# Raw Bass kernel for batch-paired cross-attention plus routed top-4 mixture-of-experts FFN, with hand-written semaphores on all five engines

A Trainium2 kernel in raw Bass, reviewed for correctness before it was run.

## The reference

~~~python
import numpy as np
import jax
import jax.numpy as jnp
def _softmax(x, axis=-1):
    return jax.nn.softmax(x, axis=axis)
def _gelu(x):
    return jax.nn.gelu(x, approximate=True)
def _silu(x):
    return jax.nn.silu(x)
def _sigmoid(x):
    return jax.nn.sigmoid(x)
def _layernorm(x, axis=-1, eps=1e-05):
    m = jnp.mean(x, axis=axis, keepdims=True)
    v = jnp.var(x, axis=axis, keepdims=True)
    return (x - m) / jnp.sqrt(v + eps)
def _scatter_add(tgt, idx, src, axis=0):
    return tgt.at[idx].add(src)
def _segment_sum(src, seg, n):
    return jax.ops.segment_sum(src, seg, n)
kernel_name = 'mk_xattn_ffn_d1_seqx_r8_bac557'
def setup_inputs(seed: int=0):
    np.random.seed(seed)
    _w = jnp.asarray
    def _rec_inputs():
        import jax
        import jax.numpy as jnp
        _rk = jax.random.key(seed)
        x = -7.109e-05 + 0.9999 * jax.random.normal(jax.random.fold_in(_rk, 1), (16, 56, 512), jnp.float32)
        _lenS = 56 - jax.random.randint(jax.random.fold_in(_rk, 7), (16,), 0, max(1, 56 // 4) + 1, jnp.int32)
        _lenS2 = 1500 - jax.random.randint(jax.random.fold_in(_rk, 8), (16,), 0, max(1, 1500 // 4) + 1, jnp.int32)
        _ctx_4096P = jax.random.normal(jax.random.fold_in(_rk, 11), (16, 16, 512), jnp.float32)
        _ctx_4096c = jax.random.dirichlet(jax.random.fold_in(_rk, 511), 0.3 * jnp.ones((16,), jnp.float32), (16, 1500))
        _ctx_4096t = jnp.einsum('bsk,bkd->bsd', _ctx_4096c, _ctx_4096P)
        _ctx_4096t = _ctx_4096t * jax.lax.rsqrt(jnp.mean(jnp.square(_ctx_4096t)) + 1e-12) * 0.953939
        ctx_4096 = -2.6191e-05 + 0.999952 * (_ctx_4096t + 0.3 * jax.random.normal(jax.random.fold_in(_rk, 611), (16, 1500, 512), jnp.float32))
        return (x, ctx_4096)
    x, ctx_4096 = _rec_inputs()
    def _L0_xattn_setup():
        import jax, jax.numpy as jnp
        import numpy as np
        TEXT_DIM = 512
        FEATURE_DIM = 512
        def _xavier_uniform(key, shape):
            fan_in, fan_out = (shape[1], shape[0])
            limit = float(np.sqrt(6.0 / (fan_in + fan_out)))
            return jax.random.uniform(key, shape, jnp.float32, -limit, limit)
        key = jax.random.key(seed)
        k1, k2, k3, k4 = jax.random.split(key, 4)
        text = jax.random.normal(k1, (8, 256, TEXT_DIM), jnp.float32)
        features = jax.random.normal(k2, (8, 72, FEATURE_DIM), jnp.float32)
        Wq = _xavier_uniform(k3, (FEATURE_DIM, TEXT_DIM))
        bq = jnp.zeros((FEATURE_DIM,), jnp.float32)
        Wk = _xavier_uniform(k4, (FEATURE_DIM, FEATURE_DIM))
        bk = jnp.zeros((FEATURE_DIM,), jnp.float32)
        return {'text': text, 'features': features, 'Wq': Wq, 'bq': bq, 'Wk': Wk, 'bk': bk}
    _L0_xattn_all = _L0_xattn_setup()
    _L0_xattn_in = {k: v for k, v in _L0_xattn_all.items() if k in ('Wq', 'bq', 'Wk', 'bk')}
    del _L0_xattn_all
    def _L0_ffn_setup():
        import jax, jax.numpy as jnp
        import numpy as np
        H = 512
        I = 256
        E = 16
        TOPK = 4
        SI = 256
        key = jax.random.key(seed)
        ks = jax.random.split(key, 9)
        s = 0.02
        return {'hidden_states': jax.random.normal(ks[0], (2, 256, H), dtype=jnp.float32), 'gate_w': jax.random.normal(ks[1], (E, H), dtype=jnp.float32) * s, 'bias': jnp.zeros((E,), dtype=jnp.float32), 'Wg': jax.random.normal(ks[2], (E, I, H), dtype=jnp.float32) * s, 'Wu': jax.random.normal(ks[3], (E, I, H), dtype=jnp.float32) * s, 'Wd': jax.random.normal(ks[4], (E, H, I), dtype=jnp.float32) * s, 'Sg': jax.random.normal(ks[5], (SI, H), dtype=jnp.float32) * s, 'Su': jax.random.normal(ks[6], (SI, H), dtype=jnp.float32) * s, 'Sd': jax.random.normal(ks[7], (H, SI), dtype=jnp.float32) * s}
    _L0_ffn_all = _L0_ffn_setup()
    _L0_ffn_in = {k: v for k, v in _L0_ffn_all.items() if k in ('gate_w', 'bias', 'Wg', 'Wu', 'Wd', 'Sg', 'Su', 'Sd')}
    del _L0_ffn_all
    return {'x': x, 'ctx_4096': ctx_4096, 'L0_xattn_Wq': _L0_xattn_in['Wq'], 'L0_xattn_bq': _L0_xattn_in['bq'], 'L0_xattn_Wk': _L0_xattn_in['Wk'], 'L0_xattn_bk': _L0_xattn_in['bk'], 'L0_ffn_gate_w': _L0_ffn_in['gate_w'], 'L0_ffn_bias': _L0_ffn_in['bias'], 'L0_ffn_Wg': _L0_ffn_in['Wg'], 'L0_ffn_Wu': _L0_ffn_in['Wu'], 'L0_ffn_Wd': _L0_ffn_in['Wd'], 'L0_ffn_Sg': _L0_ffn_in['Sg'], 'L0_ffn_Su': _L0_ffn_in['Su'], 'L0_ffn_Sd': _L0_ffn_in['Sd']}
def reference(x, ctx_4096, L0_xattn_Wq, L0_xattn_bq, L0_xattn_Wk, L0_xattn_bk, L0_ffn_gate_w, L0_ffn_bias, L0_ffn_Wg, L0_ffn_Wu, L0_ffn_Wd, L0_ffn_Sg, L0_ffn_Su, L0_ffn_Sd):
    import jax
    import jax.numpy as jnp
    def _L0_xattn_ref(text, features, Wq, bq, Wk, bk):
        import jax, jax.numpy as jnp
        import numpy as np
        TEXT_DIM = 512
        FEATURE_DIM = 512
        def _xavier_uniform(key, shape):
            fan_in, fan_out = (shape[1], shape[0])
            limit = float(np.sqrt(6.0 / (fan_in + fan_out)))
            return jax.random.uniform(key, shape, jnp.float32, -limit, limit)
        Q = jnp.einsum('btx,dx->btd', text, Wq) + bq
        K = jnp.einsum('bpx,dx->bpd', features, Wk) + bk
        scale = 1.0 / jnp.sqrt(jnp.asarray(K.shape[-1], K.dtype))
        scores = jnp.einsum('btd,bpd->btp', Q, K) * scale
        attn = jax.nn.softmax(scores, axis=-1)
        attended = jnp.einsum('btp,bpd->btd', attn, features)
        return attended
    def _L0_ffn_ref(hidden_states, gate_w, bias, Wg, Wu, Wd, Sg, Su, Sd):
        import jax, jax.numpy as jnp
        import numpy as np
        H = 512
        I = 256
        E = 16
        TOPK = 4
        SI = 256
        orig_shape = hidden_states.shape
        x = hidden_states.reshape(-1, orig_shape[-1])
        scores = jax.nn.sigmoid(x @ gate_w.T) + bias
        topk_w, topk_idx = jax.lax.top_k(scores, TOPK)
        topk_w = topk_w / (jnp.sum(topk_w, axis=-1, keepdims=True) + 1e-20)
        cw = jnp.sum(jax.nn.one_hot(topk_idx, E, dtype=x.dtype) * topk_w[..., None], axis=1)
        g = jnp.einsum('th,eih->eti', x, Wg)
        u = jnp.einsum('th,eih->eti', x, Wu)
        z = jax.nn.silu(g) * u
        zw = z * cw.T[:, :, None]
        out = jnp.einsum('eti,ehi->th', zw, Wd)
        out = out + jax.nn.silu(x @ Sg.T) * (x @ Su.T) @ Sd.T
        return out.reshape(orig_shape)
    x = x + _L0_xattn_ref(_layernorm(x, axis=-1), ctx_4096, L0_xattn_Wq, L0_xattn_bq, L0_xattn_Wk, L0_xattn_bk)
    x = x + _L0_ffn_ref(_layernorm(x, axis=-1), L0_ffn_gate_w, L0_ffn_bias, L0_ffn_Wg, L0_ffn_Wu, L0_ffn_Wd, L0_ffn_Sg, L0_ffn_Su, L0_ffn_Sd)
    return x
_drawn_inputs = setup_inputs
def setup_inputs(seed=0):
    import zlib
    import numpy as np
    out = dict(_drawn_inputs(seed))
    spreads = {'L0_xattn_bq': (0.0, 0.467), 'L0_xattn_bk': (0.0, 0.8), 'L0_ffn_bias': (0.0, 0.599)}
    factors = {'L0_ffn_gate_w': 4.863, 'L0_ffn_Wg': 3.751, 'L0_ffn_Wu': 3.692, 'L0_ffn_Wd': 3.67}
    for name, (base, spread) in spreads.items():
        noise = np.random.default_rng([zlib.crc32(name.encode()), seed]).standard_normal(out[name].shape)
        drawn = base * np.exp(spread * noise) if base else spread * noise
        out[name] = jnp.asarray(drawn.astype(out[name].dtype))
    for name, factor in factors.items():
        out[name] = (out[name] * factor).astype(out[name].dtype)
    return out
~~~

## The kernel

A first version; none has passed the check yet.

The kernel processes two batches per step. It folds the key projection into the query, so scores come straight from transposed context, then normalises, gates and runs the shared expert in a software pipeline across the engines. Each token is scattered into per-expert lists in DRAM. A plan built on the Vector engine then drives a tile loop that gathers 128 tokens, runs one expert and scatter-adds the weighted rows into the output. Weights of active experts alternate between two slots inside the retired context buffer.

~~~python
import concourse.bass as bass
from concourse import mybir
from contextlib import ExitStack
import numpy as np
BATCH, TEXT, DIM = 16, 56, 512
CTX = 1500
EXPERTS, INNER, TOPK = 16, 256, 4
P = 128
KD = DIM // P
KI = INNER // P
PAIRS = BATCH // 2
HALF = P // 2
PAIR_TOKENS = 2 * TEXT
TOKENS = BATCH * TEXT
ROW_TILE = 125
ROW_TILES = CTX // ROW_TILE
GROUPS = 3
PER_GROUP = ROW_TILES // GROUPS
CHUNKS = 3
CHUNK = CTX // CHUNKS
SPRAY = 112
SCALE = float(DIM) ** -0.5
EPS = 1e-5
REGION = 1024
TILES_MAX = -(-TOKENS // P)
DUMP = EXPERTS * REGION
RING = 8
WFREE = KD * 2 * INNER + KI * DIM
C_ID, C_TRI, C_IOTA, C_REGION = 0, P, 2 * P, 2 * P + EXPERTS
C_VALID = C_REGION + EXPERTS
C_DUMP = C_VALID + 1
C_STEP = C_DUMP + TOPK
C_TOK = C_STEP + 1
C_THR = C_TOK + 1
C_ALL = C_THR + TILES_MAX
class Chain:
    def __init__(self, eng, sem):
        self.eng, self.sem, self.base, self.n = eng, sem, 0, 0
    def mark(self, ins):
        ins.then_inc(self.sem, 1)
        self.n += 1
    def link(self, ins):
        self.mark(ins)
        self.eng.wait_ge(self.sem, self.base + self.n)
    def body(self, start, i, per):
        self.base, self.n = start + i * per, 0
    def now(self):
        return self.base + self.n
def moe_attention_kernel(nc, x, ctx, ctx_t, wq_t, bq, wk, bk, gate_t, gate_b, experts, shared,
                         consts, entry_init, out):
    fp32, bf16 = mybir.dt.float32, mybir.dt.bfloat16
    i32, u32 = mybir.dt.int32, mybir.dt.uint32
    ALU, ACT, AX = mybir.AluOpType, mybir.ActivationFunctionType, mybir.AxisListType
    h_rows = nc.dram_tensor("h_rows", [TOKENS + P, DIM], fp32, kind="Internal").ap()
    entries = nc.dram_tensor("entries", [DUMP + PAIRS * TOPK * P, 2], i32, kind="Internal").ap()
    x_v = x.rearrange("(r b) t d -> b t r d", b=2)
    nat_v = ctx.rearrange("(r b) (p g c) d -> r g p b (c d)", b=2, g=GROUPS, c=PER_GROUP)
    es = ExitStack()
    with es:
        def sb(name, shape, dt=fp32):
            return es.enter_context(nc.sbuf_tensor(name, shape, dt))
        def sem(name):
            return es.enter_context(nc.semaphore(name))
        ctx_cols = sb("ctx_cols", [P, KD * 2 * CTX])
        ctx_rows = sb("ctx_rows", [P, GROUPS, 2, PER_GROUP * DIM])
        xs = sb("xs", [P, PAIRS, DIM])
        wq_sb = sb("wq_sb", [P, KD, DIM])
        wk_sb = sb("wk_sb", [P, KD, DIM])
        shared_sb = sb("shared_sb", [P, WFREE])
        gate_sb = sb("gate_sb", [P, KD, EXPERTS])
        gate_bias = sb("gate_bias", [P, EXPERTS])
        bq_sb = sb("bq_sb", [P, KD])
        bk_sb = sb("bk_sb", [P, KD])
        cst = sb("cst", [P, C_ALL])
        tri = sb("tri", [P, P], bf16)
        ones = sb("ones", [P, P], bf16)
        zero_rows = sb("zero_rows", [P, DIM])
        neg_half = sb("neg_half", [P, 1])
        xn = sb("xn", [P, DIM])
        xn_t = sb("xn_t", [P, KD, P])
        q_t = sb("q_t", [P, KD, P])
        g_t = sb("g_t", [P, KD, P])
        probs = sb("probs", [P, CTX])
        probs_t = sb("probs_t", [P, ROW_TILES * P])
        h = sb("h", [P, DIM])
        h_t = sb("h_t", [P, KD, P])
        acc = sb("acc", [P, DIM])
        expo = sb("expo", [P, KI, P])
        expo1 = sb("expo1", [P, KI, P])
        recip = sb("recip", [P, KI, P])
        gated = sb("gated", [P, KI, P])
        z = sb("z", [P, KI, P])
        stats = sb("stats", [P, 6])
        mean_var = sb("mean_var", [P, 2])
        var_eps = sb("var_eps", [P, 1])
        rstd = sb("rstd", [P, 1])
        row_max = sb("row_max", [P, 1])
        max_c = sb("max_c", [P, 1])
        exp_bias = sb("exp_bias", [P, 1])
        row_sum = sb("row_sum", [P, 1])
        row_inv = sb("row_inv", [P, 1])
        c_sb = sb("c_sb", [P, 1])
        g_exp = sb("g_exp", [P, EXPERTS])
        g_exp1 = sb("g_exp1", [P, EXPERTS])
        g_sig = sb("g_sig", [P, EXPERTS])
        g_score = sb("g_score", [P, EXPERTS])
        top = sb("top", [P, 8])
        top_i = sb("top_i", [P, 8], u32)
        top_f = sb("top_f", [P, TOPK])
        w_sum = sb("w_sum", [P, 1])
        w_inv = sb("w_inv", [P, 1])
        onehot = sb("onehot", [P, TOPK, EXPERTS])
        picked = sb("picked", [P, EXPERTS])
        mask = sb("mask", [P, EXPERTS], bf16)
        base = sb("base", [P, EXPERTS])
        rank = sb("rank", [P, EXPERTS])
        rank_sel = sb("rank_sel", [P, TOPK, EXPERTS])
        place_f = sb("place_f", [P, TOPK])
        place = sb("place", [P, TOPK], i32)
        dump_at = sb("dump_at", [P, TOPK])
        token = sb("token", [P, 1])
        entry = sb("entry", [P, TOPK, 2], i32)
        cnt = sb("cnt", [1, EXPERTS])
        above = sb("above", [1, EXPERTS, TILES_MAX])
        n_tiles = sb("n_tiles", [1, EXPERTS])
        active = sb("active", [1, EXPERTS])
        incl = sb("incl", [1, EXPERTS])
        excl = sb("excl", [1, EXPERTS])
        turn = sb("turn", [1, EXPERTS, EXPERTS])
        turn_on = sb("turn_on", [1, EXPERTS, EXPERTS])
        turn_n = sb("turn_n", [1, EXPERTS, EXPERTS])
        turn_e = sb("turn_e", [1, EXPERTS, EXPERTS])
        plan_f = sb("plan_f", [1, 2 * EXPERTS + 2])
        plan = sb("plan", [1, 2 * EXPERTS + 2], i32)
        ring = sb("ring", [P, RING, 2], i32)
        take_at = sb("take_at", [P, 1], i32)
        add_at = sb("add_at", [P, 1], i32)
        taken = sb("taken", [P, DIM])
        taken_t = sb("taken_t", [P, KD, P])
        y_sb = sb("y_sb", [P, DIM])
        ident = cst[:, C_ID:C_ID + P]
        iota16 = cst[:, C_IOTA:C_IOTA + EXPERTS]
        region = cst[:, C_REGION:C_REGION + EXPERTS]
        valid = cst[:, C_VALID:C_VALID + 1]
        scores = es.enter_context(nc.psum_tensor("scores", [P, CHUNKS, 512], fp32))
        b3, b4, b5, b6, b7 = (es.enter_context(nc.psum_tensor(n, [P, 512], fp32))
                              for n in ("b3", "b4", "b5", "b6", "b7"))
        x_loaded, c_loaded = sem("x_loaded"), sem("c_loaded")
        wq_loaded, wk_loaded, sh_loaded = sem("wq_loaded"), sem("wk_loaded"), sem("sh_loaded")
        cols_loaded = [sem(f"cols_loaded{k}") for k in range(KD)]
        rows_loaded = [sem(f"rows_loaded{g}") for g in range(GROUPS)]
        cols_used, rows_used = sem("cols_used"), sem("rows_used")
        init_ready, init_stored = sem("init_ready"), sem("init_stored")
        var_ready, rstd_ready, xn_ready = sem("var_ready"), sem("rstd_ready"), sem("xn_ready")
        xt_ready, xnt_ready = sem("xt_ready"), sem("xnt_ready")
        q_ready, qt_ready, g_ready, gt_ready, c_read = (sem("q_ready"), sem("qt_ready"), sem("g_ready"),
                                                       sem("gt_ready"), sem("c_read"))
        scores_ready, bias_ready, probs_ready = sem("scores_ready"), sem("bias_ready"), sem("probs_ready")
        pt_ready, ptt_ready, attended_ready = sem("pt_ready"), sem("ptt_ready"), sem("attended_ready")
        x1_ready, h_ready, ht_ready, htt_ready = sem("x1_ready"), sem("h_ready"), sem("ht_ready"), sem("htt_ready")
        gate_ready, gexp_ready, mask_ready = sem("gate_ready"), sem("gexp_ready"), sem("mask_ready")
        rank_ready, rank_read, entries_ready = sem("rank_ready"), sem("rank_read"), sem("entries_ready")
        entries_stored, h_stored, acc_stored = sem("entries_stored"), sem("h_stored"), sem("acc_stored")
        up_ready, expo_ready, z_ready, y_ready, acc_ready = (sem("up_ready"), sem("expo_ready"), sem("z_ready"),
                                                             sem("y_ready"), sem("acc_ready"))
        plan_ready, entry_loaded, entry_free = sem("plan_ready"), sem("entry_loaded"), sem("entry_free")
        expert_loaded = [sem(f"expert_loaded{i}") for i in range(2)]
        expert_used = [sem(f"expert_used{i}") for i in range(2)]
        gathered, taken_used, tt_ready = sem("gathered"), sem("taken_used"), sem("tt_ready")
        ysb_ready, added = sem("ysb_ready"), sem("added")
        waited = sem("waited")
        dve_step, pool_step = sem("dve_step"), sem("pool_step")
        block = es.enter_context(nc.Block())
        def settle(eng):
            eng.sem_inc(waited, 1)
        expert_w = [ctx_cols[:, i * WFREE:(i + 1) * WFREE] for i in range(2)]
        @block.sync
        def _(sp):
            sp.dma_start(cst[:], consts).then_inc(c_loaded, 16)
            for b in range(2):
                sp.dma_start(xs[HALF * b:HALF * b + TEXT, :, :], x_v[b]).then_inc(x_loaded, 16)
            for b in range(2):
                sp.dma_start(xs[HALF * b + TEXT:HALF * (b + 1), :, :], entry_init[1]).then_inc(x_loaded, 16)
            sp.dma_start(wq_sb[:], wq_t).then_inc(wq_loaded, 16)
            sp.dma_start(bq_sb[:], bq).then_inc(wq_loaded, 16)
            sp.dma_start(wk_sb[:], wk).then_inc(wk_loaded, 16)
            sp.dma_start(bk_sb[:], bk).then_inc(wk_loaded, 16)
            def load_cols(r, k):
                sp.dma_start(ctx_cols[:, k * 2 * CTX:(k + 1) * 2 * CTX],
                             ctx_t[bass.ds(r, 1), k, :, :].rearrange("a p n -> (a p) n")).then_inc(cols_loaded[k], 16)
            def load_rows(r, g):
                v = nat_v[bass.ds(r, 1), g, :, :, :].rearrange("a p b n -> (a p) b n")
                sp.dma_start(ctx_rows[0:SPRAY, g, :, :], v[0:SPRAY]).then_inc(rows_loaded[g], 16)
                sp.dma_start(ctx_rows[SPRAY:ROW_TILE, g, :, :], v[SPRAY:ROW_TILE]).then_inc(rows_loaded[g], 16)
            for k in range(KD):
                load_cols(0, k)
            for g in range(GROUPS):
                load_rows(0, g)
            sp.dma_start(gate_sb[:], gate_t).then_inc(sh_loaded, 16)
            sp.dma_start(gate_bias[:], gate_b.to_broadcast([P, EXPERTS])).then_inc(sh_loaded, 16)
            sp.dma_start(shared_sb[:], shared).then_inc(sh_loaded, 16)
            sp.dma_start(entries[0:DUMP, :].rearrange("(p n) c -> p (n c)", p=P), entry_init[0]).then_inc(init_stored, 16)
            sp.wait_ge(init_ready, 1)
            sp.dma_start(h_rows[TOKENS:TOKENS + P, :], zero_rows[:]).then_inc(init_stored, 16)
            sp.dma_start(out[TOKENS:TOKENS + P, :], zero_rows[:]).then_inc(init_stored, 16)
            with sp.Fori(0, PAIRS - 1) as r:
                for k in range(KD):
                    sp.wait_ge(cols_used, r * KD + (k + 1))
                    load_cols(r + 1, k)
                for g in range(GROUPS):
                    sp.wait_ge(rows_used, r * GROUPS + (g + 1))
                    load_rows(r + 1, g)
            sp.wait_ge(cols_used, KD * PAIRS)
            sp.wait_ge(plan_ready, 1)
            sp.wait_ge(entries_stored, PAIRS * TOPK * 16)
            t = sp.alloc_register("sp_tile")
            sp.reg_mov(t, 0)
            with sp.Fori(0, EXPERTS // 2) as turn2:
                for s in range(2):
                    n = sp.value_load(plan[0:1, bass.ds(turn2 * 2 + s, 1)], min_val=0, max_val=TILES_MAX)
                    e = sp.value_load(plan[0:1, bass.ds(turn2 * 2 + (EXPERTS + s), 1)], min_val=0, max_val=EXPERTS - 1)
                    with sp.If(n > 0):
                        sp.wait_ge(expert_used[s], turn2)
                        sp.dma_start(expert_w[s], experts[bass.ds(e, 1), :, :].rearrange("a p n -> (a p) n")
                                     ).then_inc(expert_loaded[s], 16)
                        settle(sp)
                        with sp.Fori(0, n) as j:
                            tv = sp.snap(t, min_val=0, max_val=EXPERTS * TILES_MAX)
                            free, loaded = sp.snap(tv + 1), sp.snap(tv * 16)
                            slot, at = sp.snap(tv % RING), sp.snap((e * (REGION // P) + j) * P)
                            sp.wait_ge(entry_free, free)
                            settle(sp)
                            sp.wait_ge(entry_loaded, loaded)
                            settle(sp)
                            sp.dma_start(ring[:, bass.ds(slot, 1), :].rearrange("p a c -> p (a c)"),
                                         entries[bass.ds(at, P), :]
                                         ).then_inc(entry_loaded, 16)
                            sp.reg_add(t, t, 1)
        @block.gpsimd
        def _(pool):
            nc.gpsimd.memset(neg_half[:], -0.5).then_inc(pool_step, 1)
            nc.gpsimd.memset(zero_rows[:], 0.0).then_inc(init_ready, 1)
            pool.sem_inc(entry_free, RING)
            pool.wait_ge(pool_step, 1)
            def power(i):
                pool.wait_ge(var_ready, i + 1)
                nc.gpsimd.tensor_tensor(rstd[:], var_eps[:], neg_half[:], ALU.pow).then_inc(rstd_ready, 1)
            def scatter(r):
                pool.wait_ge(entries_ready, r + 1)
                settle(pool)
                for k in range(TOPK):
                    nc.gpsimd.indirect_dma_start(
                        entries[:, :], bass.IndirectOffsetOnAxis(ap=place[:, k:k + 1], axis=0),
                        entry[:, k, :], None).then_inc(entries_stored, 16)
            power(0)
            power(1)
            pool.wait_ge(init_stored, 48)
            with pool.Fori(1, PAIRS - 1) as p:
                power(p * 2)
                power(p * 2 + 1)
                scatter(p - 1)
            power(2 * PAIRS - 2)
            scatter(PAIRS - 2)
            power(2 * PAIRS - 1)
            scatter(PAIRS - 1)
            pool.wait_ge(plan_ready, 1)
            lead = pool.value_load(plan[0:1, 2 * EXPERTS + 1:2 * EXPERTS + 2], min_val=TOKENS * TOPK // P - 2,
                                   max_val=TOKENS * TOPK // P + EXPERTS)
            pool.wait_ge(h_stored, PAIRS * 32)
            pool.wait_ge(acc_stored, PAIRS * 32)
            def gather(t):
                pool.wait_ge(entry_loaded, (t + 1) * 16)
                nc.gpsimd.tensor_copy(take_at[:], ring[:, bass.ds(t % RING, 1), 0]).then_inc(pool_step, 1)
            def gather_start(t):
                pool.wait_ge(taken_used, t)
                settle(pool)
                nc.gpsimd.indirect_dma_start(taken[:], None, h_rows[:, :],
                                             bass.IndirectOffsetOnAxis(ap=take_at[:, 0:1], axis=0)
                                             ).then_inc(gathered, 16)
            def add(t):
                pool.wait_ge(added, t * 16)
                settle(pool)
                nc.gpsimd.indirect_dma_start(out[:, :], bass.IndirectOffsetOnAxis(ap=add_at[:, 0:1], axis=0),
                                             y_sb[:], None, compute_op=ALU.add).then_inc(added, 16)
            def add_index(t):
                nc.gpsimd.tensor_copy(add_at[:], ring[:, bass.ds(t % RING, 1), 0]).then_inc(entry_free, 1)
            def take(t):
                pool.wait_ge(gathered, t * 16)
                gather(t)
                pool.wait_ge(pool_step, t + 2)
                gather_start(t)
            def give(t):
                pool.wait_ge(added, t * 16)
                pool.wait_ge(ysb_ready, t + 1)
                add_index(t)
                pool.wait_ge(entry_free, t + (RING + 1))
                add(t)
            take(0)
            take(1)
            with pool.Fori(0, lead) as t:
                take(t + 2)
                give(t)
            pool.wait_ge(gathered, (lead + 2) * 16)
            gather_start(lead + 2)
            give(lead)
            give(lead + 1)
            pool.wait_ge(added, (lead + 2) * 16)
            pool.wait_ge(gathered, (lead + 3) * 16)
        @block.tensor
        def _(pe):
            def transposes(bank, src):
                for k in range(KD):
                    last = nc.tensor.transpose(bank[:, k * P:(k + 1) * P], src[:, k * P:(k + 1) * P], ident)
                return last
            def x_transpose(p, bank):
                pe.wait_ge(xn_ready, p + 1)
                transposes(bank, xn).then_inc(xt_ready, 1)
            def project(p):
                pe.wait_ge(xnt_ready, p + 1)
                for m in range(KD):
                    for k in range(KD):
                        last = nc.tensor.matmul(b6[:, m * P:(m + 1) * P], wq_sb[:, k, m * P:(m + 1) * P],
                                                xn_t[:, k, :], start=(k == 0), stop=(k == KD - 1))
                last.then_inc(q_ready, 1)
                pe.wait_ge(qt_ready, p + 1)
                for m in range(KD):
                    for k in range(KD):
                        last = nc.tensor.matmul(b7[:, m * P:(m + 1) * P], wk_sb[:, k, m * P:(m + 1) * P],
                                                q_t[:, k, :], start=(k == 0), stop=(k == KD - 1))
                last.then_inc(g_ready, 1)
            def project_bias(p):
                for k in range(KD):
                    last = nc.tensor.matmul(b3[:, 32:33], q_t[:, k, :], bk_sb[:, k:k + 1],
                                            start=(k == 0), stop=(k == KD - 1))
                last.then_inc(g_ready, 1)
            def score(p):
                pe.wait_ge(gt_ready, p + 1)
                pe.wait_ge(probs_ready, p)
                for k in range(KD):
                    pe.wait_ge(cols_loaded[k], (p + 1) * 16)
                    for n in range(CHUNKS):
                        for b in range(2):
                            at = (2 * k + b) * CTX + n * CHUNK
                            last = nc.tensor.matmul(scores[HALF * b:HALF * (b + 1), n, 0:CHUNK],
                                                    g_t[:, k, HALF * b:HALF * (b + 1)],
                                                    ctx_cols[:, at:at + CHUNK],
                                                    start=(k == 0), stop=(k == KD - 1))
                    last.then_inc(cols_used, 1)
            def attend(p):
                pe.wait_ge(probs_ready, p + 1)
                for g in range(GROUPS):
                    bank = (b4, b5)[g % 2]
                    if g == 1:
                        pe.wait_ge(rank_read, p)
                    if g == 2:
                        pe.wait_ge(ptt_ready, p * GROUPS + 1)
                    for c in range(PER_GROUP):
                        at = (g * PER_GROUP + c) * ROW_TILE
                        last = nc.tensor.transpose(bank[0:ROW_TILE, c * P:(c + 1) * P],
                                                   probs[:, at:at + ROW_TILE], ident)
                    last.then_inc(pt_ready, 1)
                for g in range(GROUPS):
                    pe.wait_ge(ptt_ready, p * GROUPS + (g + 1))
                    pe.wait_ge(rows_loaded[g], (p + 1) * 32)
                    for c in range(PER_GROUP):
                        for b in range(2):
                            at = (g * PER_GROUP + c) * P + HALF * b
                            first, end = g + c == 0, g * PER_GROUP + c == ROW_TILES - 1
                            last = nc.tensor.matmul(b3[HALF * b:HALF * (b + 1), :],
                                                    probs_t[0:ROW_TILE, at:at + HALF],
                                                    ctx_rows[0:ROW_TILE, g, b, c * DIM:(c + 1) * DIM],
                                                    start=first, stop=end)
                    last.then_inc(rows_used, 1)
            def h_transpose(r):
                pe.wait_ge(h_ready, r + 1)
                transposes(b4, h).then_inc(ht_ready, 1)
            def gate(r):
                pe.wait_ge(htt_ready, r + 1)
                for k in range(KD):
                    last = nc.tensor.matmul(b3[:, 0:EXPERTS], h_t[:, k, :], gate_sb[:, k, :],
                                            start=(k == 0), stop=(k == KD - 1))
                last.then_inc(gate_ready, 1)
            def ranks(r):
                pe.wait_ge(mask_ready, r + 1)
                nc.tensor.matmul(b5[:, 0:EXPERTS], tri[:], mask[:], start=True, stop=True)
                nc.tensor.matmul(b5[:, EXPERTS:2 * EXPERTS], ones[:], mask[:], start=True, stop=True
                                 ).then_inc(rank_ready, 1)
            def up(w, src_t):
                for i in range(KI):
                    bank = (b6, b7)[i]
                    for half in range(2):
                        for k in range(KD):
                            at = (2 * k + half) * INNER + i * P
                            last = nc.tensor.matmul(bank[:, half * P:(half + 1) * P], w[:, at:at + P],
                                                    src_t[:, k, :], start=(k == 0), stop=(k == KD - 1))
                    last.then_inc(up_ready, 1)
            def down(w, uses):
                for i in range(KI):
                    pe.wait_ge(z_ready, uses * KI + (i + 1))
                    at = KD * 2 * INNER + i * DIM
                    last = nc.tensor.matmul(b3[:, :], z[:, i, :], w[:, at:at + DIM],
                                            start=(i == 0), stop=(i == KI - 1))
                last.then_inc(y_ready, 1)
            def shared_expert(r):
                up(shared_sb, h_t)
                down(shared_sb, r)
            pe.wait_ge(c_loaded, 16)
            x_transpose(0, b5)
            pe.wait_ge(wq_loaded, 32)
            pe.wait_ge(wk_loaded, 32)
            project(0)
            project_bias(0)
            score(0)
            x_transpose(1, b5)
            pe.wait_ge(gt_ready, 1)
            project(1)
            pe.wait_ge(c_read, 1)
            project_bias(1)
            pe.wait_ge(sh_loaded, 48)
            pe.wait_ge(c_read, 2)
            attend(0)
            with pe.Fori(1, PAIRS - 1) as p:
                score(p)
                h_transpose(p - 1)
                x_transpose(p + 1, b5)
                gate(p - 1)
                project(p + 1)
                pe.wait_ge(gexp_ready, p)
                project_bias(p + 1)
                ranks(p - 1)
                pe.wait_ge(gt_ready, p + 2)
                pe.wait_ge(c_read, p + 2)
                shared_expert(p - 1)
                pe.wait_ge(acc_ready, p)
                attend(p)
            last_pair = PAIRS - 1
            score(last_pair)
            h_transpose(last_pair - 1)
            gate(last_pair - 1)
            ranks(last_pair - 1)
            pe.wait_ge(gexp_ready, last_pair)
            attend(last_pair)
            up(shared_sb, h_t)
            pe.wait_ge(x1_ready, PAIRS)
            down(shared_sb, last_pair - 1)
            h_transpose(last_pair)
            pe.wait_ge(acc_ready, last_pair)
            gate(last_pair)
            ranks(last_pair)
            pe.wait_ge(gexp_ready, PAIRS)
            shared_expert(last_pair)
            def tile_transpose(t):
                pe.wait_ge(gathered, (t + 1) * 16)
                transposes(b4, taken).then_inc(taken_used, 1)
            pe.wait_ge(plan_ready, 1)
            t = pe.alloc_register("pe_tile")
            pe.reg_mov(t, 0)
            tile_transpose(0)
            with pe.Fori(0, EXPERTS // 2) as turn2:
                for s in range(2):
                    n = pe.value_load(plan[0:1, bass.ds(turn2 * 2 + s, 1)], min_val=0, max_val=TILES_MAX)
                    with pe.If(n > 0):
                        pe.wait_ge(expert_loaded[s], (turn2 + 1) * 16)
                        settle(pe)
                        with pe.Fori(0, n) as j:
                            tv = pe.snap(t, min_val=0, max_val=EXPERTS * TILES_MAX)
                            pe.wait_ge(tt_ready, tv + 1)
                            up(expert_w[s], taken_t)
                            tile_transpose(tv + 1)
                            pe.wait_ge(acc_ready, PAIRS)
                            pe.wait_ge(ysb_ready, tv)
                            down(expert_w[s], tv + PAIRS)
                            pe.reg_add(t, t, 1)
                        pe.wait_ge(y_ready, pe.snap(t, min_val=0, max_val=EXPERTS * TILES_MAX) + PAIRS)
                        pe.sem_inc(expert_used[s], 1)
        @block.scalar
        def _(act):
            def copy_x_t(p, bank):
                act.wait_ge(xt_ready, p + 1)
                nc.scalar.copy(xn_t[:].rearrange("p k n -> p (k n)"), bank[:, :]).then_inc(xnt_ready, 1)
            def copy_g_t(p):
                act.wait_ge(g_ready, 2 * p + 1)
                nc.scalar.copy(g_t[:].rearrange("p k n -> p (k n)"), b7[:, :]).then_inc(gt_ready, 1)
            def softmax(p):
                act.wait_ge(bias_ready, p + 1)
                nc.scalar.activation(probs[:].rearrange("p (n c) -> p n c", n=CHUNKS), scores[:, :, 0:CHUNK],
                                     ACT.Exp, bias=exp_bias[:], scale=SCALE, accum_out=row_sum[:]
                                     ).then_inc(probs_ready, 1)
            def copy_probs_t(p):
                for g in range(GROUPS):
                    act.wait_ge(pt_ready, p * GROUPS + (g + 1))
                    nc.scalar.copy(probs_t[0:ROW_TILE, g * PER_GROUP * P:(g + 1) * PER_GROUP * P],
                                   (b4, b5)[g % 2][0:ROW_TILE, :]).then_inc(ptt_ready, 1)
            def copy_h_t(r):
                act.wait_ge(ht_ready, r + 1)
                nc.scalar.copy(h_t[:].rearrange("p k n -> p (k n)"), b4[:, :]).then_inc(htt_ready, 1)
            def store_pair(r, src, dst, done):
                for b in range(2):
                    act.dma_start(dst[bass.ds(r * PAIR_TOKENS + b * TEXT, TEXT), :],
                                  src[HALF * b:HALF * b + TEXT, :]).then_inc(done, 16)
            def gate_exp(r):
                act.wait_ge(gate_ready, r + 1)
                nc.scalar.activation(g_exp[:], b3[:, 0:EXPERTS], ACT.Exp, scale=-1.0).then_inc(gexp_ready, 1)
            def up_exp(uses):
                for i in range(KI):
                    act.wait_ge(up_ready, uses * KI + (i + 1))
                    nc.scalar.activation(expo[:, i, :], (b6, b7)[i][:, 0:P], ACT.Exp, scale=-1.0
                                         ).then_inc(expo_ready, 1)
            copy_x_t(0, b5)
            copy_g_t(0)
            copy_x_t(1, b5)
            softmax(0)
            copy_g_t(1)
            copy_probs_t(0)
            with act.Fori(1, PAIRS - 1) as p:
                act.wait_ge(h_ready, p)
                store_pair(p - 1, h, h_rows, h_stored)
                copy_h_t(p - 1)
                copy_x_t(p + 1, b5)
                gate_exp(p - 1)
                softmax(p)
                copy_g_t(p + 1)
                up_exp(p - 1)
                copy_probs_t(p)
                act.wait_ge(acc_ready, p)
                store_pair(p - 1, acc, out, acc_stored)
            last_pair = PAIRS - 1
            act.wait_ge(h_ready, last_pair)
            store_pair(last_pair - 1, h, h_rows, h_stored)
            copy_h_t(last_pair - 1)
            gate_exp(last_pair - 1)
            softmax(last_pair)
            copy_probs_t(last_pair)
            up_exp(last_pair - 1)
            act.wait_ge(h_ready, PAIRS)
            store_pair(last_pair, h, h_rows, h_stored)
            copy_h_t(last_pair)
            act.wait_ge(acc_ready, last_pair)
            store_pair(last_pair - 1, acc, out, acc_stored)
            gate_exp(last_pair)
            up_exp(last_pair)
            act.wait_ge(acc_ready, PAIRS)
            store_pair(last_pair, acc, out, acc_stored)
            act.wait_ge(plan_ready, 1)
            total = act.value_load(plan[0:1, 2 * EXPERTS:2 * EXPERTS + 1], min_val=TOKENS * TOPK // P,
                                   max_val=TOKENS * TOPK // P + EXPERTS)
            def copy_taken_t(t):
                act.wait_ge(taken_used, t + 1)
                nc.scalar.copy(taken_t[:].rearrange("p k n -> p (k n)"), b4[:, :]).then_inc(tt_ready, 1)
            copy_taken_t(0)
            with act.Fori(0, total) as t:
                up_exp(t + PAIRS)
                copy_taken_t(t + 1)
                act.wait_ge(y_ready, t + (PAIRS + 1))
                act.wait_ge(added, t * 16)
                act.wait_ge(entry_loaded, (t + 1) * 16)
                nc.scalar.activation(y_sb[:], b3[:, :], ACT.Copy,
                                     scale=ring[:, bass.ds(t % RING, 1), 1].bitcast(fp32)).then_inc(ysb_ready, 1)
        @block.vector
        def _(dve):
            ch = Chain(dve, dve_step)
            def normalise(i, src, dst, done):
                settle(dve)
                ch.link(nc.vector.bn_stats(stats[:], src))
                settle(dve)
                ch.link(nc.vector.bn_aggr(mean_var[:], stats[:]))
                nc.vector.tensor_scalar_add(var_eps[:], mean_var[:, 1:2], EPS).then_inc(var_ready, 1)
                dve.wait_ge(rstd_ready, i + 1)
                nc.vector.tensor_scalar(dst[:], src, mean_var[:, 0:1], rstd[:], ALU.subtract, ALU.mult
                                        ).then_inc(done, 1)
            def pair_x(p):
                return xs[:, bass.ds(p, 1), :].rearrange("p a n -> p (a n)")
            def norm_x(p, i):
                if not isinstance(p, int) or p > 0:
                    dve.wait_ge(xt_ready, p)
                normalise(i, pair_x(p), xn, xn_ready)
            def finish_attention(r, i):
                dve.wait_ge(probs_ready, r + 1)
                ch.link(nc.vector.reciprocal(row_inv[:], row_sum[:]))
                dve.wait_ge(rows_used, (r + 1) * GROUPS)
                nc.vector.scalar_tensor_tensor(pair_x(r), b3[:, :], row_inv[:], pair_x(r), ALU.mult, ALU.add
                                               ).then_inc(x1_ready, 1)
                dve.wait_ge(x1_ready, r + 1)
                dve.wait_ge(h_stored, r * 32)
                dve.wait_ge(ht_ready, r)
                normalise(i, pair_x(r), h, h_ready)
            def score_max(p):
                dve.wait_ge(cols_used, (p + 1) * KD)
                ch.link(nc.vector.reduce_max(row_max[:], scores[:, :, 0:CHUNK], axis=AX.XY))
                dve.wait_ge(c_read, p + 1)
                ch.link(nc.vector.tensor_scalar(max_c[:], row_max[:], c_sb[:], -SCALE, ALU.add, ALU.mult))
                nc.vector.scalar_tensor_tensor(exp_bias[:], c_sb[:], SCALE, max_c[:], ALU.mult, ALU.add
                                               ).then_inc(bias_ready, 1)
            def add_q_bias(p):
                dve.wait_ge(q_ready, p + 1)
                nc.vector.tensor_tensor(q_t[:], b6[:, :].rearrange("p (k n) -> p k n", k=KD),
                                        bq_sb[:].unsqueeze(2).to_broadcast([P, KD, P]), ALU.add
                                        ).then_inc(qt_ready, 1)
            def read_c(p):
                dve.wait_ge(g_ready, 2 * p + 2)
                dve.wait_ge(bias_ready, p)
                nc.vector.tensor_copy(c_sb[:], b3[:, 32:33]).then_inc(c_read, 1)
            def route(r):
                dve.wait_ge(gexp_ready, r + 1)
                ch.link(nc.vector.tensor_scalar_add(g_exp1[:], g_exp[:], 1.0))
                ch.link(nc.vector.reciprocal(g_sig[:], g_exp1[:]))
                ch.link(nc.vector.tensor_tensor(g_score[:], g_sig[:], gate_bias[:], ALU.add))
                settle(dve)
                ch.link(nc.vector.max(top[:], g_score[:]))
                settle(dve)
                ch.link(nc.vector.max_index(top_i[:], top[:], g_score[:]))
                ch.mark(nc.vector.reduce_sum(w_sum[:], top[:, 0:TOPK], axis=AX.X))
                ch.link(nc.vector.tensor_copy(top_f[:], top_i[:, 0:TOPK]))
                ch.link(nc.vector.tensor_tensor(onehot[:], iota16.unsqueeze(1).to_broadcast([P, TOPK, EXPERTS]),
                                                top_f[:].unsqueeze(2).to_broadcast([P, TOPK, EXPERTS]),
                                                ALU.is_equal))
                ch.link(nc.vector.reduce_sum(picked[:], onehot[:].rearrange("p k e -> p e k"), axis=AX.X))
                nc.vector.tensor_scalar(mask[:], picked[:], valid, None, ALU.mult).then_inc(mask_ready, 1)
                ch.link(nc.vector.tensor_scalar_add(w_inv[:], w_sum[:], 1e-20))
                ch.link(nc.vector.reciprocal(w_sum[:], w_inv[:]))
                dve.wait_ge(entries_stored, r * (TOPK * 16))
                nc.vector.tensor_scalar(entry[:, :, 1].bitcast(fp32), top[:, 0:TOPK], w_sum[:], None, ALU.mult)
            def enter(r):
                dve.wait_ge(rank_ready, r + 1)
                nc.vector.tensor_tensor(rank[:], b5[:, 0:EXPERTS], base[:], ALU.add)
                ch.mark(nc.vector.tensor_tensor(base[:], b5[:, EXPERTS:2 * EXPERTS], base[:], ALU.add))
                ch.link(nc.vector.tensor_copy(entry[:, :, 0], token[:].to_broadcast([P, TOPK])))
                ch.link(nc.vector.tensor_tensor(rank_sel[:], onehot[:],
                                                rank[:].unsqueeze(1).to_broadcast([P, TOPK, EXPERTS]), ALU.mult))
                ch.link(nc.vector.reduce_sum(place_f[:], rank_sel[:], axis=AX.X))
                nc.vector.scalar_tensor_tensor(place[:], place_f[:], valid, dump_at[:], ALU.mult, ALU.add
                                               ).then_inc(entries_ready, 1)
                nc.vector.tensor_scalar(dump_at[:], dump_at[:], cst[:, C_STEP:C_STEP + 1], None, ALU.add)
                nc.vector.tensor_scalar_add(token[:], token[:], float(PAIR_TOKENS)).then_inc(rank_read, 1)
            def silu_times_up(uses):
                for i in range(KI):
                    bank = (b6, b7)[i]
                    dve.wait_ge(expo_ready, uses * KI + (i + 1))
                    ch.link(nc.vector.tensor_scalar_add(expo1[:, i, :], expo[:, i, :], 1.0))
                    ch.link(nc.vector.reciprocal(recip[:, i, :], expo1[:, i, :]))
                    ch.link(nc.vector.tensor_tensor(gated[:, i, :], bank[:, 0:P], recip[:, i, :], ALU.mult))
                    nc.vector.tensor_tensor(z[:, i, :], bank[:, P:2 * P], gated[:, i, :], ALU.mult
                                            ).then_inc(z_ready, 1)
            def add_shared(r):
                dve.wait_ge(y_ready, r + 1)
                dve.wait_ge(acc_stored, r * 32)
                nc.vector.tensor_tensor(acc[:], b3[:, :], pair_x(r), ALU.add).then_inc(acc_ready, 1)
            dve.wait_ge(c_loaded, 16)
            nc.vector.tensor_copy(tri[:], cst[:, C_TRI:C_TRI + P])
            nc.vector.memset(ones[:], 1.0)
            nc.vector.tensor_copy(base[:], region)
            nc.vector.tensor_copy(dump_at[:], cst[:, C_DUMP:C_DUMP + TOPK])
            ch.link(nc.vector.tensor_copy(token[:], cst[:, C_TOK:C_TOK + 1]))
            dve.wait_ge(x_loaded, 64)
            dve.wait_ge(wq_loaded, 32)
            norm_x(0, 0)
            add_q_bias(0)
            read_c(0)
            norm_x(1, 1)
            score_max(0)
            add_q_bias(1)
            read_c(1)
            dve.wait_ge(sh_loaded, 48)
            def body(p):
                finish_attention(p - 1, p * 2)
                if not isinstance(p, int):
                    norm_x(p + 1, p * 2 + 1)
                score_max(p)
                route(p - 1)
                if not isinstance(p, int):
                    add_q_bias(p + 1)
                    read_c(p + 1)
                enter(p - 1)
            start, per = ch.now(), 28
            with dve.Fori(1, PAIRS - 1) as p:
                ch.body(start, p - 1, per)
                body(p)
                silu_times_up(p - 1)
                add_shared(p - 1)
                assert ch.n == per, ch.n
            last_pair = PAIRS - 1
            ch.base, ch.n = start + (PAIRS - 2) * per, 0
            body(last_pair)
            finish_attention(last_pair, 2 * PAIRS - 1)
            silu_times_up(last_pair - 1)
            add_shared(last_pair - 1)
            route(last_pair)
            enter(last_pair)
            dve.wait_ge(rank_read, PAIRS)
            ch.link(nc.vector.tensor_tensor(cnt[:], base[0:1, :], region[0:1, :], ALU.subtract))
            ch.link(nc.vector.tensor_tensor(above[:], cnt[:].unsqueeze(2).to_broadcast([1, EXPERTS, TILES_MAX]),
                                            cst[0:1, C_THR:C_ALL].unsqueeze(1).to_broadcast([1, EXPERTS, TILES_MAX]),
                                            ALU.is_gt))
            ch.link(nc.vector.reduce_sum(n_tiles[:], above[:], axis=AX.X))
            ch.mark(nc.vector.reduce_sum(plan_f[0:1, 2 * EXPERTS:2 * EXPERTS + 1], n_tiles[:], axis=AX.X))
            ch.link(nc.vector.tensor_scalar_min(active[:], n_tiles[:], 1.0))
            ch.link(nc.vector.tensor_tensor_scan(incl[:], cst[0:1, C_ID:C_ID + 1].to_broadcast([1, EXPERTS]),
                                                 active[:], 0.0, ALU.mult, ALU.add))
            ch.link(nc.vector.tensor_tensor(excl[:], incl[:], active[:], ALU.subtract))
            wide = [1, EXPERTS, EXPERTS]
            ch.link(nc.vector.tensor_tensor(turn[:], excl[:].unsqueeze(1).to_broadcast(wide),
                                            iota16[0:1, :].unsqueeze(2).to_broadcast(wide), ALU.is_equal))
            ch.link(nc.vector.tensor_tensor(turn_on[:], turn[:], active[:].unsqueeze(1).to_broadcast(wide), ALU.mult))
            ch.mark(nc.vector.tensor_tensor(turn_n[:], turn_on[:], n_tiles[:].unsqueeze(1).to_broadcast(wide), ALU.mult))
            ch.link(nc.vector.tensor_tensor(turn_e[:], turn_on[:], iota16[0:1, :].unsqueeze(1).to_broadcast(wide),
                                            ALU.mult))
            ch.mark(nc.vector.tensor_scalar_add(plan_f[0:1, 2 * EXPERTS + 1:], plan_f[0:1, 2 * EXPERTS:2 * EXPERTS + 1], -2.0))
            ch.mark(nc.vector.reduce_sum(plan_f[0:1, 0:EXPERTS], turn_n[:], axis=AX.X))
            ch.link(nc.vector.reduce_sum(plan_f[0:1, EXPERTS:2 * EXPERTS], turn_e[:], axis=AX.X))
            nc.vector.tensor_copy(plan[:], plan_f[:]).then_inc(plan_ready, 1)
            silu_times_up(last_pair)
            add_shared(last_pair)
            dve.wait_ge(plan_ready, 1)
            total = dve.value_load(plan[0:1, 2 * EXPERTS:2 * EXPERTS + 1], min_val=TOKENS * TOPK // P,
                                   max_val=TOKENS * TOPK // P + EXPERTS)
            start, per = ch.now(), 3 * KI
            with dve.Fori(0, total) as t:
                ch.body(start, t, per)
                silu_times_up(t + PAIRS)
                assert ch.n == per
def _constants():
    q = np.arange(P)
    c = np.zeros((P, C_ALL), np.float32)
    c[:, C_ID:C_ID + P] = np.eye(P)
    c[:, C_TRI:C_TRI + P] = q[:, None] < q[None, :]
    c[:, C_IOTA:C_IOTA + EXPERTS] = np.arange(EXPERTS)
    c[:, C_REGION:C_REGION + EXPERTS] = np.arange(EXPERTS) * REGION
    real = (q % HALF) < TEXT
    c[:, C_VALID] = real
    for k in range(TOPK):
        c[:, C_DUMP + k] = np.where(real, 0, DUMP + k * P + q)
    c[:, C_STEP] = np.where(real, 0, TOPK * P)
    c[:, C_TOK] = (q // HALF) * TEXT + np.minimum(q % HALF, TEXT - 1)
    c[:, C_THR:C_ALL] = np.arange(TILES_MAX) * P
    lists = np.zeros((P, DUMP // P, 2), np.int32)
    lists[:, :, 0] = TOKENS + np.arange(DUMP // P)[None, :] % P
    return c, lists.reshape(P, -1), np.zeros((HALF - TEXT, PAIRS, DIM), np.float32)
def kernel(**inputs):
    import concourse.bacc as _bacc
    from concourse.bass_utils import run_bass_kernel_spmd as _run
    a = {k: np.asarray(v) for k, v in inputs.items()}
    ctx = a["ctx_4096"]
    ctx_t = ctx.reshape(PAIRS, 2, ROW_TILE, ROW_TILES, KD, P).transpose(0, 4, 5, 1, 3, 2)
    def split(w):
        return w.reshape(KD, P, -1).transpose(1, 0, 2)
    def expert(wg, wu, wd):
        gu = np.stack([wg.swapaxes(-1, -2), wu.swapaxes(-1, -2)], -2)
        lead = gu.shape[:-3]
        gu = np.moveaxis(gu.reshape(*lead, KD, P, 2 * INNER), -3, -2).reshape(*lead, P, -1)
        dn = wd.swapaxes(-1, -2).reshape(*lead, KI, P, DIM)
        dn = np.moveaxis(dn, -3, -2).reshape(*lead, P, -1)
        return np.concatenate([gu, dn], -1)
    c, lists, pad = _constants()
    arrays = {
        "x": a["x"], "ctx": ctx, "ctx_t": ctx_t.reshape(PAIRS, KD, P, 2 * CTX),
        "wq_t": split(a["L0_xattn_Wq"].T), "bq": a["L0_xattn_bq"].reshape(KD, P).T,
        "wk": split(a["L0_xattn_Wk"]), "bk": a["L0_xattn_bk"].reshape(KD, P).T,
        "gate_t": split(a["L0_ffn_gate_w"].T), "gate_b": a["L0_ffn_bias"].reshape(1, EXPERTS),
        "experts": expert(a["L0_ffn_Wg"], a["L0_ffn_Wu"], a["L0_ffn_Wd"]),
        "shared": expert(a["L0_ffn_Sg"], a["L0_ffn_Su"], a["L0_ffn_Sd"]),
        "consts": c, "lists": lists, "pad": pad,
    }
    nc = _bacc.Bacc("TRN2", target_bir_lowering=False, num_devices=1)
    ins, aps = {}, {}
    for name, v in arrays.items():
        v = np.ascontiguousarray(v)
        ins[f"in_{name}"] = v
        aps[name] = nc.dram_tensor(f"in_{name}", v.shape, mybir.dt.from_np(v.dtype), kind="ExternalInput").ap()
    out = nc.dram_tensor("out_0", [TOKENS + P, DIM], mybir.dt.float32, kind="ExternalOutput").ap()
    moe_attention_kernel(nc, aps["x"], aps["ctx"], aps["ctx_t"], aps["wq_t"], aps["bq"], aps["wk"], aps["bk"],
                         aps["gate_t"], aps["gate_b"], aps["experts"], aps["shared"], aps["consts"],
                         (aps["lists"], aps["pad"]), out)
    r = _run(nc, [ins], core_ids=[0])
    return np.asarray(r.results[0]["out_0"])[:TOKENS].reshape(BATCH, TEXT, DIM)
~~~

## The check

The check is the build for the chip, then a run in the instruction-level simulator with its race detector on. The run must end, and the outputs must be finite and agree with the reference within bounds. The ways it can end:

A. it passes
B. a data race: two accesses to the same memory (SBUF, PSUM or DRAM) that nothing orders, a PSUM bank conflict among them
C. a semaphore race: a wait that different increments can meet, or an increment or clear that is not ordered with a wait and can change what the wait sees
D. deadlock or hang: instructions wait on each other for ever, whether the build finds the cycle, the simulator stops, or the run times out
E. NaN or inf turns up in an output or on the way
F. wrong values: finite, but they differ from the reference by more than the check allows
G. a read of memory that was never written or still holds another tile's data, or an access out of bounds
H. the build refuses the kernel: no space, an operand or instruction that the hardware rules do not allow, or a check of the builder such as low-precision accumulation
I. the chip stops the program with an error

## The review, before the run

**Space.** SBUF is about 190 KB per partition, mostly `ctx_cols` 48,000, `ctx_rows` 49,152, `xs` 16,384 and `shared_sb` 12,288. That fits trn2's usable 208 KiB. `scores` takes three PSUM banks and `b3`..`b7` take five, which is all eight.

**PSUM reuse.**
- `scores`: `pe.wait_ge(probs_ready, p)` precedes each refill. The max read is behind `bias_ready`, which gates the softmax.
- `b3` is the busiest bank: bias column, gate, attention and down projection. `gexp_ready`, `c_read`, `x1_ready`/`h_ready`, `acc_ready` and later `ysb_ready` separate the uses. The epilogue's extra `pe.wait_ge(x1_ready, PAIRS)` covers the reordered `down`.
- `b4`: `htt_ready` or `ptt_ready` precedes each rewrite, and `tt_ready` does so in the tile loop.
- `b5`: `xnt_ready` precedes `ranks`, and `rank_read >= p` precedes group 1 of `attend`.
- `b6`/`b7`: `qt_ready`, `gt_ready` and then `z_ready` cover them.
- Interleaved accumulation groups sit in different 64-partition halves, so one `start` clears no open group. The Trainium skill's PSUM page puts the zero region at bank × written quadrants.

**Counts.**
- The DVE loop body makes 3+2+2+11+4+6 = 28 chain increments, matching `per`. The loop runs six trips, and the epilogue base is `start + (PAIRS - 2) * per`.
- `power` indices are 0, 1, then 2p and 2p+1, then 14 and 15, matching `normalise`.
- `init_stored` reaches 48, `h_stored` and `acc_stored` 256, `entries_stored` 512. Where several DMAs share a semaphore, every wait asks for the full total before the next batch can be issued.
- Ring: slot t%8 needs `entry_free >= t+1`. The initial 8 plus one per `add_index` gives exactly the release of tile t-8. ACT's read of the slot precedes `ysb_ready`, which precedes `add_index`.
- The look-ahead transpose needs total+1 gathers, and `gather_start(lead + 2)` supplies the last.

**Deadlock.** The worst case is one tile per expert. `take(t+2)` then needs `down(t)`, because SP waits on `expert_used`. `down(t)` needs only `take(t+1)` and `give(t-2)`, both earlier in Pool order. No cycle appears in prologue, loop or epilogue either.

**Layouts.** Context row q*12+j maps to score column j*125+q and to `ctx_rows[q, g, b, c]`, so both views agree. `gu` gives column k*512+half*256+i and `dn` follows at 2048, matching `up` and `down`. Pad queries are zero rows, so they stay finite.

**Routing.** The strict triangle gives an exclusive rank. The largest list is 896 against a region of 1024. Pad destinations end at DUMP+4095, inside the tensor. Unused entries point at TOKENS + row%128, distinct within a tile, with zero weight; their `h_rows` and `out` rows are zeroed first. Scatter-add indices are therefore unique per DMA, and `added` serialises the DMAs.

**Numerics.** `c_sb` cancels in `exp_bias`. The rest is fp32, and the bf16 mask matmuls count at most 128.

**Doubtful places.**
- `scatter` issues four indirect writes into `entries` with no wait between them. Their rows are disjoint: a token's four experts differ, ranks are unique, and pads get separate slots. They race only if a detector charges each DMA with the whole `entries[:, :]`.
- `rank`, `dump_at` and `entry[:, :, 1]` carry no semaphore of their own. They rely on a later DVE increment implying earlier completion. A chain wait or `entries_ready` lies before every consumer.
- `scale=ring[:, bass.ds(t % RING, 1), 1].bitcast(fp32)` is a register-addressed pointer scalar on a Copy activation, and `ALU.pow` runs on GpSimd. Either could be refused at build.

The unserialised scatter deserves the least trust, then the dynamic scale operand. Neither is shown wrong by the code.

A 0.50, B 0.17, C 0.04, D 0.05, E 0.02, F 0.06, G 0.03, H 0.12, I 0.01

Forecast: A

## The result

The version passed the check.

## Why

The run passed, and no other try is shown. The ordering below is read from the code. Slips are marked "not run".

**Shared banks.** `b3` holds the bias column, gate logits, attention output and down projection in turn.
- In a loop trip, `h_transpose(p - 1)` waits for `h_ready`. The DVE raises it after `x1_ready`, so the old attention result has been read before `gate` writes.
- `pe.wait_ge(gexp_ready, p)` stands before `project_bias`, `pe.wait_ge(c_read, p + 2)` before the down projection, and `pe.wait_ge(acc_ready, p)` before `attend(p)`.
- The epilogue moves `down(last_pair - 1)` behind `attend(last_pair)` and adds `pe.wait_ge(x1_ready, PAIRS)`. That line repeats an order already there: `down` waits for `z_ready`, and the DVE runs `silu_times_up(last_pair - 1)` after its own `dve.wait_ge(x1_ready, r + 1)` in `finish_attention(last_pair, 2 * PAIRS - 1)`.

In `b5`, `pe.wait_ge(rank_read, p)` keeps group 1 of `attend` off counts the DVE still needs.

**Accumulation flags.** The two batches' groups in `scores` and `b3` are open together, but write partitions 0–63 and 64–127. Each start clears written bits only in its own quadrants. In `project` and `up`, groups share partitions but run one after another, and a later start leaves finished data in place. Making k the outer loop in `project` would clear the written bits of open sums, so on a chip later matmuls would overwrite them and give wrong values (not run).

**Buffers with one copy.**
- `h_t`, `z`, `expo` and `taken_t` have no wait of their own for reuse. Tensor order protects them. For example, `ht_ready` is raised after the earlier reads of `h_t`, and `up_ready` of the next use after the earlier `down` has read `z`.
- `taken` is held by `pool.wait_ge(taken_used, t)`.
- `y_sb` is held by `act.wait_ge(added, t * 16)`.

**Counts.**
- The DVE body makes 28 chain increments, checked by `assert ch.n == per, ch.n`. Six trips follow, and the epilogue sets `start + (PAIRS - 2) * per`. A wrong base would make `link` wait for an earlier value or one never reached (not run).
- `entry_free` starts at 8 and gains one per tile. The wait for `tv + 1` therefore holds tile t until tile t-8 has released its slot.
- `sp.wait_ge(entry_loaded, loaded)` keeps one list load in flight, so the shared count cannot be filled by a later load.
- Active experts are packed into the first turns by `excl`. Skipped turns come last, and `expert_used[s]` can be compared directly with `turn2`.

**Lookahead.** `tile_transpose(tv + 1)` runs for every tile, so total + 1 gathers are needed. `gather_start(lead + 2)` supplies the extra one with the old, valid `take_at`. Without it the last tile would wait for ever (not run).

**Lists in DRAM.**
- Destinations are unique: the rank is exclusive, `region` separates experts by 1024 rows, and pad rows go to `dump_at`, ending at DUMP + 4095.
- `pool.wait_ge(init_stored, 48)` puts list initialisation before every scatter.
- Unused entries name 128 different zeroed rows with weight zero, so each scatter-add has unique indices. One common dump row would repeat an index within a DMA (not run).

**Not settled.** The pass shows that the detector accepted four scatters in flight together, but not whether it judged by rows. It also does not show whether `settle` is needed, or how much margin the comparison had.

## On a chip

The Trainium skill's DMA page says transfers below 512 bytes are done as read-modify-write; `scatter` writes 8-byte entries that may be neighbours in DRAM with four DMAs in flight, and nothing shown settles whether neighbours survive on a chip. The effect of `ACT.Exp`'s approximation error on the comparison, the accuracy of `ALU.pow` on a chip, and the real timing of the bank handovers are likewise not shown.

## The review in hindsight

The forecast was right. What decided it was working the counts with numbers: 28 chain increments with the epilogue base, the ring's 8 + 1 per tile, the extra gather, and the trace of `b3` through the reordered epilogue, where the `x1_ready` line it credits repeats what `z_ready` already orders.

The least-trusted place, the unserialised scatter, was met with an argument the code supports: disjoint rows. For this check the remaining doubt concerned the detector; the chip question above stays open. The two build doubts, the register-addressed scale and `ALU.pow` on GpSimd, could not be closed by reading; the pass closed them.

One real gap is coverage. The review lists PSUM reuse bank by bank but does not trace reuse of the single SBUF buffers `h_t`, `z`, `expo`, `taken`, `taken_t` and `y_sb`. Several of these have no direct wait and depend on Tensor program order, so a fault there would have gone unseen. It also does not say why the `turn2` comparison survives inactive experts, which needs the packing done by `excl`.

## What to carry to other kernels

When a hand-synchronised pipeline reorders steps in its epilogue, trace every shared PSUM bank again there, because an order that the loop gave for free may need its own line there, or may come from another wait. With lookahead, count producers for the extra last step. For a buffer with no reuse wait, find the later increment on the reader's engine that proves the read is over, and check that the writer waits for it, directly or through other engines. Before a scatter-add, check that padding entries also have unique indices within each DMA.
